# A change to a kernel

A Trainium2 kernel in raw Bass. Each change is traced through the code before it is run; then its result is given, and at the end why.

## The inputs

From the reference program:

~~~python
kernel_name = 'mk_perceiver_d2_seqx_r8_c82c2b'
~~~

The reference program's inputs, by name, type and shape:

~~~text
x: float32 [128, 32, 128]
ctx_768: float32 [128, 257, 96]
L0_xattn_Wq: float32 [128, 1024]
L0_xattn_Wk: float32 [96, 1024]
L0_xattn_Wv: float32 [96, 1024]
L0_xattn_Wo: float32 [1024, 128]
L0_xattn_bo: float32 [128]
L0_attn_Wq: float32 [128, 16, 64]
L0_attn_Wk: float32 [128, 16, 64]
L0_attn_Wv: float32 [128, 16, 64]
L0_attn_Wo: float32 [16, 64, 128]
L0_attn_proj: float32 [64, 64]
L0_attn_W1: float32 [128, 512]
L0_attn_b1: float32 [512]
L0_attn_W2: float32 [512, 128]
L0_attn_b2: float32 [128]
L0_attn_ln1_g: float32 [128]
L0_attn_ln1_b: float32 [128]
L0_attn_ln2_g: float32 [128]
L0_attn_ln2_b: float32 [128]
L0_ffn_gate_w: float32 [8, 128]
L0_ffn_w1: float32 [8, 128, 128]
L0_ffn_b1: float32 [8, 128]
L0_ffn_w2: float32 [8, 128, 128]
L0_ffn_b2: float32 [8, 128]
L0_ffn_w3: float32 [8, 128, 128]
L0_ffn_b3: float32 [8, 128]
L0_ffn_sw1: float32 [256, 128]
L0_ffn_sw2: float32 [256, 128]
L0_ffn_sw3: float32 [128, 256]
L1_xattn_q_w: float32 [128, 128]
L1_xattn_q_b: float32 [128]
L1_xattn_kv_w: float32 [96, 256]
L1_xattn_kv_b: float32 [256]
L1_xattn_proj_w: float32 [128, 128]
L1_xattn_proj_b: float32 [128]
L1_attn_Wq: float32 [128, 128]
L1_attn_Wk: float32 [128, 128]
L1_attn_Wv: float32 [128, 128]
L1_attn_Wo: float32 [128, 128]
L1_attn_bo: float32 [128]
L1_ffn_gate_w: float32 [32, 128]
L1_ffn_expert_gate: float32 [32, 64, 128]
L1_ffn_expert_up: float32 [32, 64, 128]
L1_ffn_expert_down: float32 [32, 128, 64]
L1_ffn_shared_gate_w: float32 [64, 128]
L1_ffn_shared_up_w: float32 [64, 128]
L1_ffn_shared_down_w: float32 [128, 64]
~~~

## The kernel

This version passes the check below. Parts that the changes do not touch are left out, as marked.

~~~python
from contextlib import ExitStack
import numpy as np
import concourse.bass as bass
from concourse import mybir
F32 = mybir.dt.float32
F32R = mybir.dt.float32r
ACT = mybir.ActivationFunctionType
ALU = mybir.AluOpType
AX = mybir.AxisListType
B, N, D = 128, 32, 128
P = 128
T = B * N // P
SEQ = P // N
C, CA = 96, 97
NK = 257
H = 16
HG = 4
NQ = 3
DH0 = 64
# ... lines 20 to 23 left out
FF = 512
E0, E1 = 8, 32
# ... lines 26 to 42 stand in the diff
        sb = lambda n, s: ctx.enter_context(nc.sbuf_tensor(n, s, F32))
        self.x = sb("x", [P, T, D])
        self.stats = sb("stats", [P, T, 6])
        self.mean = sb("mean", [P, T])
        self.half = sb("half", [P, 5, T])
# ... lines 48 to 50 left out
        self.ident = sb("ident", [P, P])
        self.sems = []
        self.ps = ctx.enter_context(nc.psum_tensor("ps", [P, 8, 512], F32))
    def sem(self, name):
        self.sems.append(self.nc.alloc_semaphore(name))
        return self.sems[-1]
    def clear_sems(self):
# ... lines 58 to 69 stand in the diff
    nc.vector.tensor_tensor(h[:, 0, :], col(1), col(4), ALU.add)
    nc.vector.tensor_tensor(h[:, 1, :], col(1), col(4), ALU.subtract)
    nc.vector.tensor_tensor(h[:, 2, :], col(2), col(5), ALU.add).then_inc(ln, 1)
# ... lines 73 to 75 left out
    nc.vector.tensor_scalar(h[:, 4, :], h[:, 2, :], 1.0 / D, eps, ALU.mult, ALU.add).then_inc(ln, 1)
    dve.wait_ge(ln, 2)
    nc.vector.scalar_tensor_tensor(k.var_eps[:, :], h[:, 3, :], 0.25, h[:, 4, :], ALU.mult, ALU.add).then_inc(ln, 1)
# ... lines 79 to 84 left out
def normalise(nc, k, out, t):
    return nc.vector.tensor_scalar(out, at(k.x, t), k.mean[:, bass.ds(t, 1)], k.rstd[:, bass.ds(t, 1)],
                                   ALU.subtract, ALU.mult)
def split(nc, dve, hi, lo, src, count, n):
    nc.vector.tensor_copy(hi, src).then_inc(count, 1)
    dve.wait_ge(count, n + 1)
# ... lines 91 to 95 left out
def stage_xattn(nc, k, w, ctx_q, ctx_k, ctx_l, last_mask, scratch, next_loads, x_dram, ident):
    name = "l0"
# ... lines 98 to 140 stand in the diff
            tile(0, 0, 1, first=True)
            with eng.Fori(0, (T - 4) // 2) as i:
# ... lines 143 to 148 left out
        def _(sp):
            def load_q(t, j):
# ... lines 151 to 178 stand in the diff
                    sp.dma_start(last_w[row:row + HG, :, :],
                                 scratch.rearrange("(t b) (g h d) -> b h g t d", b=SEQ, g=HG, h=HG)[b, h4]
                                 ).then_inc(lw_in, 16)
            for dst, src in next_loads:
                sp.dma_start(dst[:], src).then_inc(next_in, 16)
            with sp.Fori(1, T // 2) as i:
                for j in range(2):
                    sp.wait_ge(s_mm, 4 * (2 * i + j) - 4)
                    load_q(2 * i + j, j)
                    sp.wait_ge(o_mm, 4 * (2 * i + j) - 4)
                    load_k(2 * i + j, j)
            sp.wait_ge(next_in, 16 * len(next_loads))
        @block.tensor
# ... lines 192 to 201 stand in the diff
                pe.wait_ge(qk_in, 32)
                for h in range(H):
                    c, r = h // 2, 64 * (h % 2)
# ... lines 205 to 233 stand in the diff
                    if c == NQ - 1 and last_chunk is not None:
                        pe.wait_ge(q_sb, last_chunk)
                    for hg in range(HG):
                        r = N * hg
# ... lines 238 to 341 stand in the diff
                    nc.vector.tensor_reduce(nmax[:, par, 2 * half:2 * half + 2],
                                            ps[:, S_B + 2 * half:S_B + 2 * half + 2, 0:NK], AX.X, ALU.max,
                                            negate=True).then_inc(nm_ok, 1)
# ... lines 345 to 393 stand in the diff
                    nc.vector.nop(nofuse=True)
                nc.vector.bn_stats(at(k.stats, t), at(k.x, t)).then_inc(counted, 1)
# ... lines 396 to 402 stand in the diff
            for par in range(2):
                values(par)
            maxima(0, 0)
            dve.wait_ge(made, 4)
# ... lines 407 to 449 stand in the diff
                    for g in range(2):
                        made_a = ps[:, 2 * par + g, :].rearrange("p (r c n) -> p c r n", r=2, c=2)
                        to = A2[:, n, par:HG:2, 2 * N * g:2 * N * g + 2 * N].rearrange("p c (r m) -> p c r m", r=2)
                        last = nc.scalar.mul(to, made_a[:, :, :, N * n:N * n + N], scale)
# ... lines 454 to 478 stand in the diff
                nc.gpsimd.tensor_tensor(last_bd[:, j, :, :], last_pT[:, None, :].to_broadcast([P, SEQ, N]),
# ... lines 480 to 491 stand in the diff
    sizes = {"ka": [CA, D], "va": [CA, D], "wq": [P, D], "wo": [P, D], "hm4": [P, HG], "head_mask": [P, H], "qb": [P, 1]}
    sb = lambda n, size: ctx.enter_context(nc.sbuf_tensor(f"l1_{n}", size, F32))
    bufs = {n: sb(n, size) for n, size in sizes.items()}
    bufs["ctxl"], bufs["last_m"], bufs["ctxT"] = sb("ctxl", [CA, B]), sb("last_m", [P, SEQ]), sb("ctxT", [CA, 3, SEQ * NK])
# ... lines 496 to 498 left out
def stage_heads(nc, k, w, bufs, ctx_t, scratch, next_loads):
    name = "l1"
    with ExitStack() as ctx:
        sb = lambda n, s: ctx.enter_context(nc.sbuf_tensor(f"{name}_{n}", s, F32))
        sem = lambda n: k.sem(f"{name}_{n}")
        ps = k.ps
        scale = DH1 ** -0.5
        ka, va, wq, wo, hm4, hm, qb, ctxl, last_m, ctxT = [bufs[n] for n in (
# ... lines 507 to 510 left out
        W = sb("W", [B, H, D])
        made, v_ok, masked, w_sb = sem("made"), sem("v_ok"), sem("masked"), sem("w_sb")
        K_W, V_AT = NK - 1, NK
        kv = sb("kv", [P, 2, SEQ, 2 * NK])
        xn, xnT, qT = sb("xn", [P, D]), sb("xnT", [P, P]), sb("qT", [P, P])
        shift = sb("shift", [P, T])
        qbd = sb("qbd", [P, 2, SEQ, HG, N])
        probs = sb("probs", [P, SEQ, HG, NK])
        nmax, den, rden = sb("nmax", [P, SEQ, HG]), sb("den", [P, SEQ, HG]), sb("rden", [P, SEQ, HG])
        pT = sb("pT", [P, 2, 2, HG * P])
        last_p = sb("last_p", [P, 2, N])
        last_pT = sb("last_pT", [P, N])
        last_bd = sb("last_bd", [P, SEQ, N])
        last_w = sb("last_w", [P, T, D])
        oT = sb("oT", [P, 2, HG, SEQ, N])
        S_B, T_B, KV_B, O_B = 0, 4, 6, 7
        X_AT, Q_AT, OUT_AT = 0, P, 2 * P
        ln, sh_ok, xn_ok, xt_mm, xt_sb = sem("ln"), sem("sh_ok"), sem("xn_ok"), sem("xt_mm"), sem("xt_sb")
        q_mm, q_sb, qbd_ok, kl_ok = sem("q_mm"), sem("q_sb"), sem("qbd_ok"), sem("kl_ok")
        kv_mm, kv_sb, s_mm, nm_ok, exp_ok = sem("kv_mm"), sem("kv_sb"), sem("s_mm"), sem("nm_ok"), sem("exp_ok")
        rd_ok, norm_ok, lp_ok = sem("rd_ok"), sem("norm_ok"), sem("lp_ok")
        t_mm, pt_ok, o_mm, o_sb = sem("t_mm"), sem("pt_ok"), sem("o_mm"), sem("o_sb")
        lt_ok, last_ok, out_mm, x_ok = sem("lt_ok"), sem("last_ok"), sem("out_mm"), sem("x_ok")
        cleared, lp_set, w_out, lw_in, next_in = sem("cleared"), sem("lp_set"), sem("w_out"), sem("lw_in"), sem("next_in")
# ... lines 535 to 572 left out
            def turn_x(t):
                pe.wait_ge(xn_ok, t + 1)
                nc.tensor.transpose(ps[:, T_B, X_AT:X_AT + P], xn[:, :], k.ident[:, :]).then_inc(xt_mm, 1)
            def queries(t):
                pe.wait_ge(xt_sb, t + 1)
                nc.tensor.matmul(ps[:, T_B, Q_AT:Q_AT + P], wq[:, :], xnT[:, :], start=True, stop=True).then_inc(q_mm, 1)
# ... lines 579 to 687 left out
            def maxima(v, b, half):
                dve.wait_ge(s_mm, v + 1)
                nc.vector.tensor_reduce(nmax[:, b, 2 * half:2 * half + 2],
                                        ps[:, S_B + 2 * half:S_B + 2 * half + 2, 0:NK], AX.X, ALU.max,
                                        negate=True).then_inc(nm_ok, 1)
# ... lines 693 to 695 left out
            def moved(v, b):
                for kt in range(2):
                    dve.wait_ge(t_mm, 2 * v + kt + 1)
                    nc.vector.tensor_copy(pT[:, b % 2, kt, :], ps[:, T_B + kt, :]).then_inc(pt_ok, 1)
# ... lines 700 to 702 left out
            def residual(t):
                dve.wait_ge(out_mm, t + 1)
                xt = at(k.x, t)
                nc.vector.tensor_tensor(xt, ps[:, T_B, OUT_AT:OUT_AT + D], xt, ALU.add).then_inc(x_ok, 1)
            def count(t):
                dve.wait_ge(x_ok, t + 1)
                nc.vector.nop(nofuse=True)
                nc.vector.bn_stats(at(k.stats, t), at(k.x, t))
# ... lines 711 to 755 left out
            def normal(t):
                nc.scalar.activation(xn[:, :], at(k.x, t), ACT.Identity, bias=shift[:, bass.ds(t, 1)],
                                     scale=k.rstd[:, bass.ds(t, 1)]).then_inc(xn_ok, 1)
            def turned(t):
                act.wait_ge(xt_mm, t + 1)
                nc.scalar.copy(xnT[:, :], ps[:, T_B, X_AT:X_AT + P]).then_inc(xt_sb, 1)
# ... lines 762 to 765 left out
            def exps(v, b, half):
                act.wait_ge(nm_ok, 2 * v + half + 1)
                for hg in (2 * half, 2 * half + 1):
                    nc.scalar.activation(probs[:, b, hg, :], ps[:, S_B + hg, 0:NK], ACT.Exp,
                                         bias=nmax[:, b, hg:hg + 1], accum_out=den[:, b, hg:hg + 1]
                                         ).then_inc(exp_ok, 1)
# ... lines 772 to 849 left out
def performer_weights(nc, ctx, w):
# ... lines 851 to 854 left out
    bufs = {n: ctx.enter_context(nc.sbuf_tensor(f"enc_{n}", size, F32)) for n, size in sizes.items()}
    return bufs, [(bufs[n], w[n]) for n in sizes]
def stage_performer(nc, k, bufs, kept):
    dn = float(DH0) ** -0.25
    with ExitStack() as ctx:
        sb = lambda n, s: ctx.enter_context(nc.sbuf_tensor(f"enc_{n}", s, F32))
        ps = k.ps
# ... lines 862 to 864 left out
        w1, w2, b1, rows = [bufs[n] for n in ("w1", "w2", "b1", "rows")]
        with ExitStack() as att:
            sb = lambda n, s: att.enter_context(nc.sbuf_tensor(f"enc_{n}", s, F32))
            sbr = lambda n, s: att.enter_context(nc.sbuf_tensor(f"enc_{n}", s, F32R))
# ... lines 869 to 881 left out
            pr, pT = sb("pr", [P, H, N]), sb("pT", [P, H, N])
# ... lines 883 to 1114 left out
                def turned(g):
                    act.wait_ge(xt_mm, g + 1)
                    if g > 1:
                        act.wait_ge(xl_ok, g - 1)
                    nc.scalar.copy(xf[:, g % 2, :], ps[:, X_B + g % 2, :]).then_inc(xf_ok, 1)
# ... lines 1120 to 1172 left out
                def residual(t, j):
                    dve.wait_ge(xr_ok, t + 1)
                    dve.wait_ge(wo_mm, t + 1)
                    nc.vector.tensor_tensor(at(res, t), ps[:, BD, 0:D], xr[:, j, :], ALU.add).then_inc(res_ok, 1)
                def count(t):
                    dve.wait_ge(res_ok, t + 1)
                    nc.vector.nop(nofuse=True)
                    nc.vector.bn_stats(at(k.stats, t), at(res, t))
# ... lines 1181 to 1329 left out
                def normal(g, j):
                    for n in range(PART):
                        t = PART * g + n
                        nc.vector.tensor_scalar(n4[:, j, n, :], at(res, t), k.mean[:, bass.ds(t, 1)],
                                                k.rstd[:, bass.ds(t, 1)], ALU.subtract, ALU.mult).then_inc(n_ok, 1)
# ... lines 1335 to 1379 left out
                def turned(g, j):
                    act.wait_ge(tr_mm, g + 1)
                    nc.scalar.copy(nT[:, j, :], ps[:, T_B + j, :]).then_inc(tr_ok, 1)
# ... lines 1383 to 1480 left out
    xn, xnT = sb("xn_r", [P, 2, D]), sb("xnT_r", [P, 2, P])
    xn_ok, xt_mm, xt_sb, lg_mm = sem("xn_ok_r"), sem("xt_mm_r"), sem("xt_sb_r"), sem("lg_mm")
    ps = k.ps
# ... lines 1484 to 1509 left out
        sb = lambda n, s: ctx.enter_context(nc.sbuf_tensor(f"m0_{n}", s, F32))
        sbr = lambda n, s: ctx.enter_context(nc.sbuf_tensor(f"m0_{n}", s, F32R))
        sem = lambda n: k.sem(f"m0_{n}")
        ps = k.ps
# ... lines 1514 to 1518 left out
        wide, bias = sbr("wide", [P, 4, ED]), sbr("bias", [P, 3, ED])
        one, ones = sb("one", [P, P]), sbr("ones", [P, P])
        xs, xt, rt = sbr("xs", [P, T, 2, P]), sbr("xt", [P, 2, 2, P]), sbr("rt", [P, 2, P])
# ... lines 1522 to 1528 left out
        z, hT, g3, pr = sb("z", [P, ED]), sb("hT", [P, ED]), sb("g3", [P, ED]), sb("pr", [P, ED])
        half, quarter, y = sb("half", [P, 4 * D]), sb("quarter", [P, 2 * D]), sb("y", [P, D])
        sa, sh = sb("sa", [P, 2 * P]), sb("sh", [P, 2 * P])
        (g_in, w_in, ln, sh_set, xv_ok, xa_ok, xt_mm, xf_ok, xh_ok, xl_ok, lg_mm, st, ex_ok, rp_mm, rp_ok, rk, gain_ok) = [
            sem(n) for n in ("g_in w_in ln sh_set xv_ok xa_ok xt_mm xf_ok xh_ok xl_ok lg_mm st ex_ok rp_mm rp_ok rk "
                             "gain_ok").split()]
# ... lines 1535 to 1540 left out
        next_in, row_ok = sem("next_in"), sem("row_ok")
        H1, X3, HT, UP, ZO = 0, 2, 4, 6, 7
        X_B, L_B, R_B = 0, 2, 4
# ... lines 1544 to 1546 left out
        both = lambda pair: ps[:, pair:pair + 2, :].rearrange("p a b -> p (a b)")
# ... lines 1548 to 1666 left out
            def turned(g):
                act.wait_ge(xt_mm, g + 1)
                nc.scalar.copy(xf[:, 4 * g:4 * g + 4, :], four(X_B + g % 2)).then_inc(xf_ok, 1)
# ... lines 1670 to 1705 left out
            def normal(g):
                if g > 1:
                    dve.wait_ge(xt_mm, g - 1)
                for n in (0, 1):
                    last = normalise(nc, k, xn4[:, g % 2, n, :], 4 * g + n)
                last.then_inc(xv_ok, 1)
# ... lines 1712 to 1743 left out
            def count(t):
                dve.wait_ge(sum_ok, t + 1)
                nc.vector.nop(nofuse=True)
                nc.vector.bn_stats(at(k.stats, t), at(k.x, t))
# ... lines 1748 to 1886 left out
        sb = lambda n, s: ctx.enter_context(nc.sbuf_tensor(f"al_{n}", s, F32))
        sem = lambda n: k.sem(f"al_{n}")
        ps = k.ps
        wq, wk, wv, wo, bo, alibi, hm4 = bufs
        wide, raw = moe["wide"], (moe["wg"], moe["wu"])
        HALF = wide.shape[-1] // 2
        next_in, wh_ok = sem("next_in"), sem("wh_ok")
# ... lines 1894 to 1896 left out
        xn, xnT = sb("xn", [P, D]), sb("xnT", [P, 2, P])
# ... lines 1898 to 1900 left out
        e, pT = sb("e", [P, H, N]), sb("pT", [P, 2, H, N])
# ... lines 1902 to 1908 left out
        S_B, KQ_B, V_B, O_B, X_B = 0, 4, 5, 6, 7
# ... lines 1910 to 2000 left out
            def normal(t):
                nc.scalar.activation(xn[:, :], at(k.x, t), ACT.Identity, bias=shift[:, bass.ds(t, 1)],
                                     scale=k.rstd[:, bass.ds(t, 1)]).then_inc(xn_ok, 1)
# ... lines 2004 to 2048 left out
            def residual(t):
                dve.wait_ge(bo_ok, t + 1)
                dve.wait_ge(wo_mm, t + 1)
                xt = at(k.x, t)
                nc.vector.tensor_tensor(xt, ps[:, X_B, W_AT:W_AT + D], xt, ALU.add).then_inc(x_ok, 1)
# ... lines 2054 to 2057 left out
            def count(t):
                dve.wait_ge(x_ok, t + 2)
                nc.vector.nop(nofuse=True)
                nc.vector.bn_stats(at(k.stats, t), at(k.x, t))
# ... lines 2062 to 2099 left out
def stage_moe1(nc, k, bufs, out_dram, comb_d):
    NX, NG, NCH, RANK_OPS = E1 + 1, T // 4, E1 // 2 + 1, 14
    NV, TURN_AT, LAG = NG * NCH, 10, 2
    BLOCKS = [(0, 2), (2, 6), (6, 12), (12, NCH)]
    with ExitStack() as ctx:
        sb = lambda n, s: ctx.enter_context(nc.sbuf_tensor(f"m1_{n}", s, F32))
        sbr = lambda n, s: ctx.enter_context(nc.sbuf_tensor(f"m1_{n}", s, F32R))
        sem = lambda n: k.sem(f"m1_{n}")
        ps = k.ps
        wd, wide, gate, lower = [bufs[n] for n in ("wd", "wide", "gate", "lower")]
        xs = sbr("xs", [P, T, 2, P])
# ... lines 2111 to 2119 left out
        (ln, sh_ok, xv_ok, xa_ok, xt_mm, xf_ok, xh_ok, xl_ok, lg_mm, sg_sc, ones_ok, rk) = [sem(n) for n in (
            "ln sh_ok xv_ok xa_ok xt_mm xf_ok xh_ok xl_ok lg_mm sg_sc ones_ok rk").split()]
        (g_mm, u_mm, sg_ok, hh_ok, h_ok, dn_mm, cb_ok, ct_mm, ct_ok, ct_out, x_ok, stored) = [sem(n) for n in (
            "g_mm u_mm sg_ok hh_ok h_ok dn_mm cb_ok ct_mm ct_ok ct_out x_ok stored").split()]
        back = [sem(f"back{n}") for n in range(len(BLOCKS))]
        GU_B, CT_B, ACC = 0, 4, 6
        X_B, L_B, FIRST_B = 0, 2, 5
# ... lines 2127 to 2237 left out
            def turned(g):
                act.wait_ge(xt_mm, g + 1)
                nc.scalar.copy(turned_in(g), four(X_B + g % 2)).then_inc(xf_ok, 1)
# ... lines 2241 to 2274 left out
            def normal(g):
                if g > 1:
                    dve.wait_ge(xt_mm, g - 1)
                for n in (0, 1):
                    last = normalise(nc, k, xn4[:, g % 2, n, :], 4 * g + n)
                last.then_inc(xv_ok, 1)
# ... lines 2281 to 2378 left out
        def _(pool):
# ... lines 2380 to 2382 left out
            def weigh(v, g, c):
                rows, n = rows_of(c), block_of(c)
# ... lines 2385 to 2389 left out
                nc.gpsimd.tensor_tensor(h, h, cb[0:rows, c, :], ALU.mult).then_inc(h_ok, 1)
# ... lines 2391 to 2394 left out
def program(nc, d, out, scratch, kept, combined):
    with ExitStack() as ctx:
        k = Core(nc, ctx)
# ... lines 2398 to 2404 stand in the diff
            heads, heads_loads = heads_weights(nc, layer1, {n[3:]: a for n, a in d.items() if n.startswith("a1_")},
# ... lines 2406 to 2412 left out
def layout(v):
    f = np.float32
    rows = lambda a, n=P: np.broadcast_to(np.asarray(a), (n, np.asarray(a).shape[-1]))
    x = np.asarray(v["x"]).reshape(B * N, D)
    c = np.asarray(v["ctx_768"])
# ... lines 2418 to 2435 stand in the diff
    d["a1_wo"] = np.asarray(v["L1_xattn_proj_w"])
# ... lines 2437 to 2475 left out
    both = lambda e, sh: np.concatenate([np.asarray(v[e]).reshape(E1 * I1, D), np.asarray(v[sh])]).T
# ... lines 2477 to 2492 left out
    scratch = nc.dram_tensor("scratch", (B, H * D), F32, kind="Internal").ap()
# ... lines 2494 to 2498 left out
~~~

## The check

Each version is built for the chip and then run in the instruction-level simulator with its race detector on. The run must end, and the outputs must be finite and agree with the reference within bounds. A version can fail by a data race, a semaphore race, a deadlock, NaN or inf, wrong values, a read of memory that it has not written, or a refusal by the build. The simulator fills memory that was never written with NaN and refuses most reads of bytes that still belong to an earlier tile.

## Change 1, to the kernel above

~~~diff
--- before.py
+++ after.py
@@ -26,17 +26,6 @@
 I1 = 64
 def at(ap, t):
     return ap[:, bass.ds(t, 1), :].rearrange("p t n -> p (t n)")
-class Chain:
-    def __init__(self, eng, sem, per_tile):
-        self.eng, self.sem, self.per, self.base, self.n = eng, sem, per_tile, 0, 0
-    def tile(self, t):
-        self.base, self.n = t * self.per, 0
-    def done(self, ins):
-        self.n += 1
-        ins.then_inc(self.sem, 1)
-        self.eng.wait_ge(self.sem, self.base + self.n)
-    def end(self):
-        assert self.n == self.per, (self.n, self.per)
 class Core:
     def __init__(self, nc, ctx):
         self.nc = nc
@@ -58,12 +47,6 @@
         self.nc.clear_and_free_semaphores(self.sems)
         self.nc.all_engine_barrier()
         self.sems = []
-def add_to_x_and_count(nc, k, chain, t, psum, bias, xs=None):
-    xt = at(k.x, t)
-    chain.done(nc.vector.tensor_tensor(xt, psum, xt, ALU.add))
-    chain.done(nc.vector.tensor_tensor(xt, xt, bias, ALU.add))
-    nc.vector.nop(nofuse=True)
-    return nc.vector.bn_stats(at(k.stats, t), xt)
 def rstd_dve(nc, k, dve, ln, eps):
     col = lambda n: k.stats[:, :, n:n + 1].rearrange("p t o -> p (t o)")
     h = k.half
@@ -98,43 +81,51 @@
     with ExitStack() as ctx:
         sb = lambda n, s: ctx.enter_context(nc.sbuf_tensor(f"{name}_{n}", s, F32))
         sem = lambda n: k.sem(f"{name}_{n}")
+        ps = k.ps
+        scale = DH0 ** -0.5
+        NB = 8
         A2 = sb("A2", [P, NQ, HG, P])
-        U2 = sb("U2", [P, NQ * HG, D])
-        bo = sb("bo", [P, D])
-        W = sb("W", [B, H, D])
-        w_in = sem("w_in")
-        ps = k.ps
-        made, a_sb, ua_sb, uv_sb = sem("made"), sem("a_sb"), sem("ua_sb"), sem("uv_sb")
-        wa_sb, wv_sb, u2a_sb, u2v_sb = sem("wa_sb"), sem("wv_sb"), sem("u2a_sb"), sem("u2v_sb")
-        U = sb("U", [CA, H, D])
+        U2 = sb("U2", [P, NQ, HG, D])
+        KW = SEQ * NB * C
+        early = sb("early", [P, H // 2 * (2 * D + 2 * CA)])
+        half_h = lambda at_n, n: early[:, at_n:at_n + H // 2 * n].rearrange("p (c n) -> p c n", c=H // 2)
+        wqT, wo = half_h(0, D), half_h(H // 2 * D, D)
+        wkT, wvT = half_h(H * D, CA), half_h(H * D + H // 2 * CA, CA)
+        late = sb("late", [P, 2 * H * D])
+        W = late[:, 0:H * D].rearrange("p (h d) -> p h d", h=H)
+        U = late[0:CA, H * D:2 * H * D].rearrange("p (h d) -> p h d", h=H)
+        oT = [late[:, j * NQ * HG * P:(j + 1) * NQ * HG * P].rearrange("p (k g b n) -> p k g b n", k=NQ, g=HG, b=SEQ)
+              for j in range(2)]
         ctxl = sb("ctxl", [CA, B])
-        wqT, wkT = sb("wqT", [P, H // 2, D]), sb("wkT", [P, H // 2, CA])
-        wvT, wo = sb("wvT", [P, H // 2, CA]), sb("wo", [P, H // 2, D])
-        scale = DH0 ** -0.5
-        x_in, qk_in, vo_in = [sem(f"x_in{q}") for q in range(4)], sem("qk_in"), sem("vo_in")
         ctxQ = sb("ctxQ", [P, 2, NQ, SEQ * NK])
-        ctxK = sb("ctxK", [P, 2, SEQ * 2 * C])
+        ctxK0 = sb("ctxK", [P, KW])
+        ctxK = [a[:, 0:KW].rearrange("p (b m c) -> p b m c", b=SEQ, m=NB) for a in (ctxK0, early)]
         xn = sb("xn", [P, D])
         xnT = sb("xnT", [P, P])
         q1 = sb("q1", [P, 2, NQ, SEQ, HG * N])
-        probs = sb("probs", [P, SEQ, HG, NK])
+        probs = sb("probs", [P, 2, HG, NK])
+        pn = sb("pn", [P, 2, HG, NB * N])
         nmax, den, rden = sb("nmax", [P, SEQ, HG]), sb("den", [P, SEQ, HG]), sb("rden", [P, SEQ, HG])
-        pT = sb("pT", [P, 2, HG * P])
+        pT = sb("pT", [P, 2, HG, NB, N])
         last_p = sb("last_p", [P, 2, N])
         last_pT = sb("last_pT", [P, N])
         last_bd = sb("last_bd", [P, 2, SEQ, N])
         last_m = sb("last_m", [P, SEQ])
         last_w = sb("last_w", [P, T, D])
-        oT = sb("oT", [P, 2, NQ * HG, SEQ, N])
-        S_B, T_B, A_B, O_B, X_AT = 0, 4, 6, 7, NQ * P
+        S_B, W_B = 0, 4
+        Q_B, Y_B, X_B = S_B, W_B, W_B + 1
+        parts = {1: range(0, 3), 2: range(3, 6), 3: range(6, NQ * HG)}
+        made, ua_sb, uv_sb, a_sb = sem("made"), sem("ua_sb"), sem("uv_sb"), sem("a_sb")
+        wa_sb, wv_sb, u2a_sb, u2v_sb = sem("wa_sb"), sem("wv_sb"), sem("u2a_sb"), sem("u2v_sb")
+        w_in, qk_in, vo_in = sem("w_in"), sem("qk_in"), sem("vo_in")
+        x_in = [sem(f"x_in{q}") for q in range(4)]
         ln, xn_ok, xt_mm, xt_sb = sem("ln"), sem("xn_ok"), sem("xt_mm"), sem("xt_sb")
         q_mm, q_sb, s_mm, nm_ok = sem("q_mm"), sem("q_sb"), sem("s_mm"), sem("nm_ok")
-        exp_ok, norm_ok, t_mm = sem("exp_ok"), sem("norm_ok"), sem("t_mm")
-        pt_a, pt_v, o_mm, o_sb = sem("pt_a"), sem("pt_v"), sem("o_mm"), sem("o_sb")
-        out_mm, x_ok, steps, last_ok = sem("out_mm"), sem("x_ok"), sem("steps"), sem("last_ok")
+        exp_ok, rd_ok, norm_ok, pt_ok = sem("exp_ok"), sem("rd_ok"), sem("norm_ok"), sem("pt_ok")
+        o_mm, oa_sb, ov_sb = sem("o_mm"), sem("oa_sb"), sem("ov_sb")
+        out_mm, x_ok, last_ok = sem("out_mm"), sem("x_ok"), sem("last_ok")
         m_in, cleared, w_out, lw_in = sem("m_in"), sem("cleared"), sem("w_out"), sem("lw_in")
-        counted = sem("counted")
-        next_in, rd_ok, lp_ok, lp_set, lt_ok = sem("next_in"), sem("rd_ok"), sem("lp_ok"), sem("lp_set"), sem("lt_ok")
+        counted, next_in, lp_ok, lp_set, lt_ok = sem("counted"), sem("next_in"), sem("lp_ok"), sem("lp_set"), sem("lt_ok")
         ctx_in = [sem("ctx_in0"), sem("ctx_in1")]
         block = ctx.enter_context(nc.Block())
         def tiles(eng, tile):
@@ -151,28 +142,29 @@
                 sp.dma_start(ctxQ[:, j, :, :].rearrange("p c n -> p (c n)"), ctx_q[bass.ds(t, 1), :, :].rearrange(
                     "t c n -> c (t n)")).then_inc(ctx_in[j], 16)
             def load_k(t, j):
-                sp.dma_start(ctxK[:, j, :], ctx_k[bass.ds(t, 1), :, :].rearrange(
+                sp.dma_start((ctxK0, early)[j][:, 0:KW], ctx_k[bass.ds(t, 1), :, :].rearrange(
                     "t c n -> c (t n)")).then_inc(ctx_in[j], 16)
-            sp.dma_start(wqT[:], w["wqT"]).then_inc(qk_in, 16)
-            sp.dma_start(wkT[:], w["wkT"]).then_inc(qk_in, 16)
+            sp.dma_start(wqT, w["wqT"]).then_inc(qk_in, 16)
+            sp.dma_start(wkT, w["wkT"]).then_inc(qk_in, 16)
             for q in range(4):
                 sp.dma_start(k.x[:, q * T // 4:(q + 1) * T // 4, :], x_dram.rearrange(
                     "(q t p) d -> q p t d", q=4, p=P)[q]).then_inc(x_in[q], 16)
-            sp.dma_start(wvT[:], w["wvT"]).then_inc(vo_in, 16)
-            sp.dma_start(wo[:], w["wo"]).then_inc(vo_in, 16)
+            sp.dma_start(wvT, w["wvT"]).then_inc(vo_in, 16)
+            sp.dma_start(wo, w["wo"]).then_inc(vo_in, 16)
             sp.dma_start(k.ident[:, :], ident).then_inc(w_in, 16)
             load_q(0, 0)
             sp.dma_start(ctxl[:], ctx_l).then_inc(w_in, 16)
-            sp.dma_start(bo[:], w["bo"]).then_inc(w_in, 16)
             load_k(0, 0)
             sp.dma_start(last_m[:, :], last_mask).then_inc(m_in, 16)
             load_q(1, 1)
-            load_k(1, 1)
             sp.wait_ge(wa_sb, 2)
             sp.wait_ge(wv_sb, 2)
-            sp.dma_start(scratch, W[:, :, :].rearrange("p h d -> p (h d)")).then_inc(w_out, 16)
+            sp.dma_start(scratch, W.rearrange("p h d -> p (h d)")).then_inc(w_out, 16)
+            sp.wait_ge(made, 5)
+            load_k(1, 1)
             sp.wait_ge(w_out, 16)
             sp.wait_ge(cleared, 1)
+            sp.dma_start(last_w[SEQ * HG:SEQ * HG + 1, :, :], w["bo"]).then_inc(lw_in, 16)
             for h4 in range(HG):
                 for b in range(SEQ):
                     row = N * h4 + HG * b
@@ -192,10 +184,10 @@
         def _(pe):
             def turn_x(t):
                 pe.wait_ge(xn_ok, t + 1)
-                nc.tensor.transpose(ps[:, O_B, X_AT:X_AT + P], xn[:, :], k.ident[:, :]).then_inc(xt_mm, 1)
-            def queries(c):
+                nc.tensor.transpose(ps[:, X_B, 0:P], xn[:, :], k.ident[:, :]).then_inc(xt_mm, 1)
+            def queries(c, bank=Q_B):
                 for h in range(HG):
-                    last_i = nc.tensor.matmul(ps[:, T_B + 1, h * P:h * P + P], A2[:, c, h, :], xnT[:, :],
+                    last_i = nc.tensor.matmul(ps[:, bank, h * P:h * P + P], A2[:, c, h, :], xnT[:, :],
                                               start=True, stop=True)
                 last_i.then_inc(q_mm, 1)
             def make_queries():
@@ -205,29 +197,30 @@
                     last_i = nc.tensor.matmul(ps[:, 2 * (h % 2) + c // 4, (c % 4) * P:(c % 4) * P + CA],
                                               wqT[r:r + 64, c, :], wkT[r:r + 64, c, :], start=True, stop=True)
                 last_i.then_inc(made, 1)
-            def make_values(half):
+            def make_values(half, bank):
                 for h in range(8 * half, 8 * half + 8):
                     c, r = h // 2, 64 * (h % 2)
-                    last_i = nc.tensor.matmul(ps[0:CA, T_B + 2 * (h % 2), (c % 4) * P:(c % 4) * P + P],
+                    last_i = nc.tensor.matmul(ps[0:CA, bank + 2 * (h % 2), (c % 4) * P:(c % 4) * P + P],
                                               wvT[r:r + 64, c, :], wo[r:r + 64, c, :], start=True, stop=True)
                 last_i.then_inc(made, 1)
             def make_last():
-                pe.wait_ge(uv_sb, 2)
                 for g in range(HG):
-                    last_i = nc.tensor.matmul(ps[:, T_B + g, :], ctxl[:, :], U[:, HG * g:HG * g + HG, :],
+                    last_i = nc.tensor.matmul(ps[:, W_B + g, :], ctxl[:, :], U[:, HG * g:HG * g + HG, :],
                                               start=True, stop=True)
                 last_i.then_inc(made, 1)
             def make_chunks():
                 pe.wait_ge(wa_sb, 2)
                 pe.wait_ge(wv_sb, 2)
                 pe.nop(nofuse=True)
-                for h in range(H):
-                    c, q, i, r = h // 2, 64 * (h % 2), h % HG, N * (h // HG)
+                for g in range(HG):
+                    for i in range(NQ):
+                        c, q = 2 * g + i // 2, 64 * (i % 2)
+                        nc.tensor.matmul(ps[0:C, W_B + i, g * D:g * D + D], wvT[q:q + 64, c, 0:C], wo[q:q + 64, c, :],
+                                         start=True, stop=True)
+                for g in range(HG):
                     for n in range(NQ):
-                        bank = T_B + 2 * (i % 2) + n // 2
-                        at_n = (2 * (n % 2) + i // 2) * D
-                        last_i = nc.tensor.matmul(ps[r:r + N, bank, at_n:at_n + D], wvT[q:q + 64, c, N * n:N * n + N],
-                                                  wo[q:q + 64, c, :], start=True, stop=True)
+                        last_i = nc.tensor.matmul(ps[C:P, W_B + n, g * D:g * D + D], wvT[64:P, 2 * g + 1, N * n:N * n + N],
+                                                  wo[64:P, 2 * g + 1, :], start=True, stop=True)
                 last_i.then_inc(made, 1)
             def scores(b, j, last_chunk=None):
                 for c in range(NQ):
@@ -238,104 +231,99 @@
                         last_i = nc.tensor.matmul(ps[:, S_B + hg, 0:NK], q1[r:r + N, j, c, b, :],
                                                   ctxQ[r:r + N, j, c, b * NK:b * NK + NK], start=c == 0, stop=c == NQ - 1)
                 last_i.then_inc(s_mm, 1)
-            def sum_heads(n, j, t):
-                if n == 0:
-                    pe.wait_ge(o_sb, 4 * t + 5)
-                    pe.wait_ge(x_ok, t + 1)
-                for i in range(HG * n, HG * n + HG):
-                    nc.tensor.matmul(ps[:, A_B, 0:D], oT[:, j, i, :, :].rearrange("c b n -> c (b n)"), U2[:, i, :],
-                                     start=i == 0, stop=False)
-                if n == NQ - 1:
-                    pe.wait_ge(lw_in, 16 * HG * SEQ)
+            def weigh_ctx(v, b, j):
+                pe.wait_ge(pt_ok, v + 1)
+                pe.wait_ge(oa_sb, v + 1)
+                pe.wait_ge(ov_sb, v + 1)
+                pe.nop(nofuse=True)
+                for m in range(NB):
+                    for h in range(HG):
+                        r = N * h
+                        last_i = nc.tensor.matmul(ps[0:C, W_B + h, 0:P], ctxK[j][r:r + N, b, m, :], pT[r:r + N, b % 2, :, m, :],
+                                                  start=m == 0, stop=m == NB - 1)
+                last_i.then_inc(o_mm, 1)
+            def sum_heads(t, j, items, end):
+                for i in items:
+                    n, g = i // HG, i % HG
+                    last_i = nc.tensor.matmul(ps[:, Y_B, 0:D], oT[j][:, n, g, :, :].rearrange("p b n -> p (b n)"),
+                                              U2[:, n, g, :], start=i == items[0], stop=not end and i == items[-1])
+                if end:
+                    pe.wait_ge(lw_in, 16 * (HG * SEQ + 1))
                     pe.wait_ge(last_ok, t + 1)
                     pe.nop(nofuse=True)
-                    nc.tensor.matmul(ps[:, A_B, 0:D], last_bd[:, j, :, :].rearrange("p b n -> p (b n)"),
-                                     at(last_w, t), start=False, stop=True).then_inc(out_mm, 1)
-            def turn_probs(t, b, has_query):
-                u = 4 * t + b
-                pe.wait_ge(norm_ok, u + 1)
-                if has_query:
-                    pe.wait_ge(q_sb, NQ * t + NQ + b)
-                for kt in range(2):
-                    for hg in range(HG):
-                        last_i = nc.tensor.transpose(ps[:, T_B + kt, hg * P:hg * P + P],
-                                                     probs[:, b, hg, kt * P:kt * P + P], k.ident[:, :])
-                    last_i.then_inc(t_mm, 1)
-            def weigh_ctx(v, b, j):
-                pe.wait_ge(pt_a, v + 1)
-                pe.wait_ge(pt_v, v + 1)
-                pe.wait_ge(o_sb, v + 1)
-                for c in range(NQ):
-                    for kt in range(2):
-                        at_k = (b * 2 + kt) * C + N * c
-                        for hg in range(HG):
-                            last_i = nc.tensor.matmul(ps[N * hg:N * hg + N, O_B, c * P:c * P + P],
-                                                      ctxK[:, j, at_k:at_k + N], pT[:, kt, P * hg:P * hg + P],
-                                                      start=kt == 0, stop=kt == 1)
-                last_i.then_inc(o_mm, 1)
+                    last_i = nc.tensor.matmul(ps[:, Y_B, 0:D], last_bd[:, j, :, :].rearrange("p b n -> p (b n)"),
+                                              at(last_w, t), start=False, stop=True)
+                last_i.then_inc(out_mm, 1)
             def tile(t, j, fills, first=False, x_after=True, last=False):
                 for b in range(SEQ):
                     u = 4 * t + b
                     start_unit = first and b == 0
-                    has_query = not last and b > 0
-                    has_x = not last and b == 0
-                    if has_query:
-                        pe.wait_ge(pt_v, u)
-                        queries(b - 1)
-                    if has_x:
-                        if not first:
-                            pe.wait_ge(o_sb, u)
-                        turn_x(t + 1)
                     if b < SEQ - 1:
+                        if not last:
+                            pe.wait_ge(q_sb, NQ * t + NQ + b)
                         pe.wait_ge(exp_ok, 4 * u + 4)
                         scores(b + 1, j)
                     elif not last:
-                        pe.wait_ge(q_sb, NQ * t + 2 * NQ - 1)
+                        pe.wait_ge(q_sb, NQ * t + 2 * NQ)
                         pe.wait_ge(ctx_in[1 - j], 32 * fills)
                         pe.wait_ge(exp_ok, 4 * u + 4)
-                        scores(0, 1 - j, last_chunk=NQ * t + 2 * NQ)
-                    if has_x:
-                        pe.wait_ge(xt_sb, t + 2)
+                        scores(0, 1 - j)
                     if start_unit:
                         make_chunks()
                         pe.wait_ge(u2a_sb, 2)
-                        pe.wait_ge(u2v_sb, 2)
-                    if not start_unit:
+                        pe.wait_ge(u2v_sb, 1)
+                        turn_x(1)
+                    else:
+                        if b == (1 if first else 0) and not last:
+                            pe.wait_ge(xt_sb, t + 2)
+                        if not first:
+                            pe.wait_ge(x_ok, 3 * t - 2 + max(b - 1, 0))
                         weigh_ctx(u - 1, (b - 1) % SEQ, j if b else 1 - j)
-                    turn_probs(t, b, has_query)
-                    if b < NQ and not first:
-                        sum_heads(b, 1 - j, t - 1)
+                    if b < NQ and not last:
+                        if start_unit:
+                            pe.wait_ge(xt_sb, 2)
+                        pe.wait_ge(exp_ok, 4 * u + 5)
+                        queries(b)
+                    if b > 0 and not first:
+                        pe.wait_ge(oa_sb, 4 * t + 1)
+                        pe.wait_ge(ov_sb, u + 1)
+                        sum_heads(t - 1, 1 - j, parts[b], b == SEQ - 1)
+                    if b == SEQ - 1 and x_after:
+                        pe.wait_ge(ov_sb, u + 1)
+                        turn_x(t + 2)
             make_queries()
             pe.wait_ge(vo_in, 32)
-            make_values(0)
-            pe.wait_ge(w_in, 48)
+            make_values(0, W_B)
+            pe.wait_ge(w_in, 32)
             turn_x(0)
             pe.wait_ge(ua_sb, 2)
-            make_values(1)
+            make_values(1, S_B)
             pe.wait_ge(xt_sb, 1)
             for c in range(NQ):
                 pe.wait_ge(a_sb, 2 * c + 2)
-                if c:
-                    pe.wait_ge(q_sb, c)
-                queries(c)
+                if c == 2:
+                    pe.wait_ge(q_sb, 1)
+                queries(c, (W_B + 3, X_B)[c % 2])
+            pe.wait_ge(uv_sb, 2)
             pe.wait_ge(q_sb, NQ)
             pe.wait_ge(ctx_in[0], 32)
             scores(0, 0)
             make_last()
-            pe.wait_ge(wv_sb, 2)
             tiles(pe, tile)
+            pe.wait_ge(x_ok, 3 * T - 2)
             weigh_ctx(4 * T - 1, SEQ - 1, (T - 1) % 2)
-            for n in range(NQ):
-                sum_heads(n, (T - 1) % 2, T - 1)
+            pe.wait_ge(oa_sb, 4 * T + 1)
+            pe.wait_ge(ov_sb, 4 * T + 1)
+            sum_heads(T - 1, (T - 1) % 2, range(NQ * HG), True)
         @block.vector
         def _(dve):
             def turned(t):
                 dve.wait_ge(xt_mm, t + 1)
-                nc.vector.tensor_copy(xnT[:, :], ps[:, O_B, X_AT:X_AT + P]).then_inc(xt_sb, 1)
+                nc.vector.tensor_copy(xnT[:, :], ps[:, X_B, 0:P]).then_inc(xt_sb, 1)
             def moved(v, b, j):
                 dve.wait_ge(o_mm, v + 1)
-                nc.vector.tensor_copy(oT[:, j, :, b, :], ps[:, O_B, 0:NQ * P].rearrange("c (h n) -> c h n", n=N)
-                                      ).then_inc(o_sb, 1)
+                nc.vector.tensor_copy(oT[j][0:C, :, :, b, :], ps[0:C, W_B:W_B + NQ, 0:P].rearrange(
+                    "c k (g n) -> c k g n", n=N)).then_inc(ov_sb, 1)
             def maxima(u, par):
                 dve.wait_ge(s_mm, u + 1)
                 for half in range(2):
@@ -345,49 +333,59 @@
             def inverse(u, b):
                 dve.wait_ge(exp_ok, 4 * u + 4)
                 nc.vector.reciprocal(rden[:, b, :], den[:, b, :]).then_inc(rd_ok, 1)
+            def turn_probs(u, b):
+                dve.wait_ge(norm_ok, u + 1)
+                nc.vector.transpose(pT[:, b % 2, :, :, :].rearrange("p g m n -> p (g m n)"),
+                                    pn[:, b % 2, :, :].rearrange("p g n -> p (g n)")).then_inc(pt_ok, 1)
             def turn_last(t, j):
                 dve.wait_ge(lp_ok, 4 * t + 4)
                 nc.vector.transpose(last_pT[:, :], last_p[:, j, :]).then_inc(lt_ok, 1)
-            def chunk(par, n):
-                many = 2 - n
-                return nc.vector.tensor_copy(
-                    U2[:, :, :].rearrange("p (n i) d -> p n i d", n=NQ)[:, 2 * n:2 * n + many, par:HG:2, :],
-                    ps[:, T_B + 2 * par + n, 0:2 * many * D].rearrange("p (n c m) -> p n c m", n=many, c=2))
-            def residual(t):
-                dve.wait_ge(out_mm, t + 1)
-                add_to_x_and_count(nc, k, chain, t, ps[:, A_B, 0:D], bo[:, :]).then_inc(x_ok, 1)
+            def residual(n, t):
+                dve.wait_ge(out_mm, n + 1)
+                xt = at(k.x, t)
+                nc.vector.tensor_tensor(xt, ps[:, Y_B, 0:D], xt, ALU.add).then_inc(x_ok, 1)
+            def count(n, t):
+                dve.wait_ge(x_ok, n + 2)
+                nc.vector.nop(nofuse=True)
+                nc.vector.bn_stats(at(k.stats, t), at(k.x, t))
             def tile(t, j, fills, first=False, x_after=True, last=False):
-                chain.tile(0 if first else 2 * t - 2)
                 for b in range(SEQ):
                     u = 4 * t + b
-                    if b == 0 and not last:
-                        turned(t + 1)
-                    if b < SEQ - 1 or not last:
-                        maxima(u + 1, (b + 1) % SEQ)
-                    if b == 2 and x_after:
-                        normalise(nc, k, xn[:, :], t + 2).then_inc(xn_ok, 1)
-                    if not (first and b == 0):
-                        moved(u - 1, (b - 1) % SEQ, j if b else 1 - j)
+                    has_s = b < SEQ - 1 or not last
                     if b == 0 and not first:
                         turn_last(t - 1, 1 - j)
+                    if has_s:
+                        maxima(u + 1, (b + 1) % SEQ)
                     if first and b == 0:
                         dve.wait_ge(made, 5)
-                        for n in range(2):
-                            chunk(1, n).then_inc(u2v_sb, 1)
-                    dve.wait_ge(t_mm, 2 * u + 2)
-                    nc.vector.tensor_copy(pT[:, 1, :], ps[:, T_B + 1, :]).then_inc(pt_v, 1)
-                    if b < SEQ - 1 or not last:
+                        nc.vector.tensor_copy(U2[:, 1, :, :], ps[:, W_B + 1, :].rearrange("p (g d) -> p g d", g=HG)
+                                              ).then_inc(u2v_sb, 1)
+                        turned(1)
+                        dve.wait_ge(w_out, 16)
+                    else:
+                        moved(u - 1, (b - 1) % SEQ, j if b else 1 - j)
+                    turn_probs(u, b)
+                    if has_s:
                         inverse(u + 1, (b + 1) % SEQ)
-                    if b == NQ - 1 and not first:
-                        residual(t - 1)
+                    if b > 0 and not first:
+                        residual(3 * t - 4 + b, t - 1)
+                        if b == SEQ - 1:
+                            count(3 * t - 1, t - 1)
+                    if b == 0 and x_after:
+                        normalise(nc, k, xn[:, :], t + 2).then_inc(xn_ok, 1)
+                    if b == SEQ - 1 and x_after:
+                        turned(t + 2)
             def values(par):
-                nc.vector.tensor_copy(U[:, 8 + par:16:2, :], ps[0:CA, T_B + 2 * par, :].rearrange(
+                nc.vector.tensor_copy(U[:, 8 + par:16:2, :], ps[0:CA, S_B + 2 * par, :].rearrange(
                     "p (c n) -> p c n", c=4)).then_inc(uv_sb, 1)
             def last_values(g):
-                nc.vector.tensor_copy(W[:, HG * g:HG * g + HG, :], ps[:, T_B + g, :].rearrange(
+                nc.vector.tensor_copy(W[:, HG * g:HG * g + HG, :], ps[:, W_B + g, :].rearrange(
                     "p (c n) -> p c n", c=HG)).then_inc(wv_sb, 1)
             dve.sem_inc(x_ok, 1)
+            dve.sem_inc(ov_sb, 1)
             nc.vector.memset(last_p[:, :, :], 0.0).then_inc(lp_set, 1)
+            dve.wait_ge(lp_set, 1)
+            nc.vector.memset(last_p[0:N, :, SEQ * HG:SEQ * HG + 1], 1.0).then_inc(lp_set, 1)
             for t in range(T):
                 if t % (T // 4) == 0:
                     dve.wait_ge(x_in[4 * t // T], 16)
@@ -396,7 +394,6 @@
             dve.wait_ge(counted, T)
             rstd_dve(nc, k, dve, ln, EPS_LN)
             normalise(nc, k, xn[:, :], 0).then_inc(xn_ok, 1)
-            chain = Chain(dve, steps, 1)
             turned(0)
             normalise(nc, k, xn[:, :], 1).then_inc(xn_ok, 1)
             dve.wait_ge(made, 3)
@@ -407,43 +404,49 @@
             for g in (3, 0):
                 last_values(g)
             inverse(0, 0)
-            dve.sem_inc(o_sb, 1)
             tiles(dve, tile)
             moved(4 * T - 1, SEQ - 1, (T - 1) % 2)
             turn_last(T - 1, (T - 1) % 2)
-            residual(T - 1)
+            residual(3 * T - 3, T - 1)
+            count(3 * T - 3, T - 1)
         @block.scalar
         def _(act):
-            def exps(u, par):
+            def exps(u, par, again=True):
+                if again:
+                    act.wait_ge(lp_ok, u - 1)
                 for hg in range(HG):
                     if hg % 2 == 0:
                         act.wait_ge(nm_ok, 2 * u + hg // 2 + 1)
-                    nc.scalar.activation(probs[:, par, hg, :], ps[:, S_B + hg, 0:NK], ACT.Exp,
+                    nc.scalar.activation(probs[:, par % 2, hg, :], ps[:, S_B + hg, 0:NK], ACT.Exp,
                                          bias=nmax[:, par, hg:hg + 1], accum_out=den[:, par, hg:hg + 1]
                                          ).then_inc(exp_ok, 1)
-            def chunk(par, n):
-                many = 2 - n
-                return nc.scalar.copy(
-                    U2[:, :, :].rearrange("p (n i) d -> p n i d", n=NQ)[:, 2 * n:2 * n + many, par:HG:2, :],
-                    ps[:, T_B + 2 * par + n, 0:2 * many * D].rearrange("p (n c m) -> p n c m", n=many, c=2))
-            def queries(n, j, i):
+            def queries(n, j, i, bank=Q_B):
                 act.wait_ge(q_mm, n + 1)
                 nc.scalar.copy(q1[:, j, i, :, :].rearrange("c b (h n) -> c h b n", h=HG),
-                                      ps[:, T_B + 1, :].rearrange("c (h b n) -> c h b n", h=HG, b=SEQ)
-                                      ).then_inc(q_sb, 1)
+                               ps[:, bank, :].rearrange("c (h b n) -> c h b n", h=HG, b=SEQ)).then_inc(q_sb, 1)
+            def moved(v, b, j):
+                act.wait_ge(o_mm, v + 1)
+                for n in range(NQ):
+                    last = nc.scalar.copy(oT[j][C:P, n, :, b, :], ps[N * n:N * n + N, W_B + NQ, 0:P].rearrange(
+                        "c (g n) -> c g n", n=N))
+                last.then_inc(oa_sb, 1)
             def tile(t, j, fills, first=False, x_after=True, last=False):
                 for b in range(SEQ):
                     u = 4 * t + b
-                    if b and not last:
-                        queries(NQ * t + NQ + b - 1, 1 - j, b - 1)
+                    start_unit = first and b == 0
                     if b < SEQ - 1 or not last:
-                        exps(u + 1, (b + 1) % SEQ)
-                    if first and b == 0:
+                        exps(u + 1, (b + 1) % SEQ, again=not start_unit)
+                    if start_unit:
                         act.wait_ge(made, 5)
-                        for n in range(2):
-                            chunk(0, n).then_inc(u2a_sb, 1)
-                    act.wait_ge(t_mm, 2 * u + 1)
-                    nc.scalar.copy(pT[:, 0, :], ps[:, T_B, :]).then_inc(pt_a, 1)
+                        for n in (0, 2):
+                            nc.scalar.copy(U2[:, n, :, :], ps[:, W_B + n, :].rearrange("p (g d) -> p g d", g=HG)
+                                           ).then_inc(u2a_sb, 1)
+                        act.wait_ge(w_out, 16)
+                    if b < NQ and not last:
+                        queries(NQ * t + NQ + b, 1 - j, b)
+                    if not start_unit:
+                        moved(u - 1, (b - 1) % SEQ, j if b else 1 - j)
+            act.sem_inc(oa_sb, 1)
             act.wait_ge(made, 1)
             for n in range(NQ):
                 for par in range(2):
@@ -454,25 +457,27 @@
                     last.then_inc(a_sb, 1)
             act.wait_ge(made, 2)
             for par in range(2):
-                nc.scalar.copy(U[:, par:8:2, :], ps[0:CA, T_B + 2 * par, :].rearrange("p (c n) -> p c n", c=4)
+                nc.scalar.copy(U[:, par:8:2, :], ps[0:CA, W_B + 2 * par, :].rearrange("p (c n) -> p c n", c=4)
                                ).then_inc(ua_sb, 1)
             rstd_act(nc, k, act, ln)
             for i in range(NQ):
-                queries(i, 0, i)
-            exps(0, 0)
+                queries(i, 0, i, (W_B + 3, X_B)[i % 2])
+            exps(0, 0, again=False)
             act.wait_ge(made, 4)
             for g in (1, 2):
-                nc.scalar.copy(W[:, HG * g:HG * g + HG, :], ps[:, T_B + g, :].rearrange("p (c n) -> p c n", c=HG)
+                nc.scalar.copy(W[:, HG * g:HG * g + HG, :], ps[:, W_B + g, :].rearrange("p (c n) -> p c n", c=HG)
                                ).then_inc(wa_sb, 1)
             tiles(act, tile)
+            moved(4 * T - 1, SEQ - 1, (T - 1) % 2)
         @block.gpsimd
         def _(pool):
-            def normal(u, b, j):
+            def normal(u, b, j, again):
                 pool.wait_ge(rd_ok, u + 1)
-                pr = probs[:, b, :, 0:NK - 1]
-                nc.gpsimd.tensor_tensor(pr, pr, rden[:, b, :, None].to_broadcast([P, HG, NK - 1]),
-                                        ALU.mult).then_inc(norm_ok, 1)
-                nc.gpsimd.tensor_tensor(last_p[:, j, HG * b:HG * b + HG], probs[:, b, :, NK - 1], rden[:, b, :],
+                if again:
+                    pool.wait_ge(pt_ok, u - 1)
+                nc.gpsimd.tensor_tensor(pn[:, b % 2, :, :], probs[:, b % 2, :, 0:NK - 1],
+                                        rden[:, b, :, None].to_broadcast([P, HG, NK - 1]), ALU.mult).then_inc(norm_ok, 1)
+                nc.gpsimd.tensor_tensor(last_p[:, j, HG * b:HG * b + HG], probs[:, b % 2, :, NK - 1], rden[:, b, :],
                                         ALU.mult).then_inc(lp_ok, 1)
             def spread_last(t, j):
                 pool.wait_ge(lt_ok, t + 1)
@@ -480,12 +485,12 @@
                                         last_m[:, :, None].to_broadcast([P, SEQ, N]), ALU.mult).then_inc(last_ok, 1)
             def tile(t, j, fills, first=False, x_after=True, last=False):
                 for b in range(SEQ):
-                    normal(4 * t + b, b, j)
+                    normal(4 * t + b, b, j, again=not first or b > 1)
                     if b == 0 and not first:
                         spread_last(t - 1, 1 - j)
             nc.gpsimd.memset(last_w[:, :, :], 0.0).then_inc(cleared, 1)
             pool.wait_ge(m_in, 16)
-            pool.wait_ge(lp_set, 1)
+            pool.wait_ge(lp_set, 2)
             tiles(pool, tile)
             spread_last(T - 1, (T - 1) % 2)
 def heads_weights(nc, ctx, w, ctx_t, ctx_l, last_mask):
@@ -2398,7 +2403,7 @@
         with ExitStack() as layer0:
             enc, enc_loads = performer_weights(nc, layer0, {n[2:]: a for n, a in d.items() if n.startswith("e_")})
             stage_xattn(nc, k, {n[3:]: a for n, a in d.items() if n.startswith("a0_")},
-                        d["ctx_q"], d["ctx_k"], d["ctx_l"], d["last_mask"], scratch, enc_loads, d["x"], d["ident"])
+                        d["ctx_q"], d["ctx_k"], d["ctx_l"], d["last_mask1"], scratch, enc_loads, d["x"], d["ident"])
             stage_performer(nc, k, enc, kept)
         k.clear_sems()
         with ExitStack() as layer1:
@@ -2418,18 +2423,18 @@
     ca = np.concatenate([c, np.ones((B, NK, 1), f)], axis=2).reshape(T, SEQ, NK, CA)
     ctx_t = ca.transpose(0, 3, 1, 2).reshape(T, CA, SEQ * NK)[:, :C]
     ctx_q = np.tile(ctx_t.reshape(T, NQ, N, SEQ * NK).transpose(0, 2, 1, 3), (1, HG, 1, 1)).reshape(T, P, NQ * SEQ * NK)
-    ctx_k = ca[:, :, :256, :C].reshape(T, SEQ, 2, P, C).transpose(0, 3, 1, 2, 4).reshape(T, P, SEQ * 2 * C)
+    ctx_k = ca[:, :, :256, :C].reshape(T, SEQ, 8, N, C).transpose(0, 3, 1, 2, 4).reshape(T, N, SEQ * 8 * C)
+    ctx_k = np.tile(ctx_k, (1, HG, 1))
     ctx_l = ca[:, :, 256].reshape(B, CA).T
     last_mask = np.tile(np.repeat(np.eye(2 * SEQ, SEQ, dtype=f), HG, axis=0), (HG, 1))
     pad = lambda a: np.concatenate([a, np.zeros((a.shape[0], 1), f)], axis=1)
     two = lambda a: a.reshape(H // 2, P, a.shape[1]).transpose(1, 0, 2)
-    d = {"x": x, "ident": np.eye(P, dtype=f), "ctx_t": ctx_t, "ctx_q": ctx_q, "ctx_k": ctx_k, "ctx_l": ctx_l,
-         "last_mask": last_mask}
+    d = {"x": x, "ident": np.eye(P, dtype=f), "ctx_t": ctx_t, "ctx_q": ctx_q, "ctx_k": ctx_k, "ctx_l": ctx_l}
     d["a0_wqT"] = two(np.asarray(v["L0_xattn_Wq"]).T)
     d["a0_wkT"] = two(pad(np.asarray(v["L0_xattn_Wk"]).T))
     d["a0_wvT"] = two(pad(np.asarray(v["L0_xattn_Wv"]).T))
     d["a0_wo"] = two(np.asarray(v["L0_xattn_Wo"]))
-    d["a0_bo"] = rows(v["L0_xattn_bo"])
+    d["a0_bo"] = np.tile(np.asarray(v["L0_xattn_bo"])[None, None], (1, T, 1))
     kv = np.concatenate([np.asarray(v["L1_xattn_kv_w"]), np.asarray(v["L1_xattn_kv_b"])[None]], axis=0)
     d["a1_ka"], d["a1_va"] = kv[:, :D], kv[:, D:]
     d["a1_wq"] = np.asarray(v["L1_xattn_q_w"])
~~~

### Trace

1. Hunks in order, without judgement.
- `Chain` and `add_to_x_and_count` go.
- Buffers: `early` holds wqT, wo, wkT, wvT and later ctxK of parity 1. `late` holds W, U and later both oT. `pn` is new, probs drops to two slots, pT becomes [P,2,4,8,32].
- Banks: scores 0-3, `Q_B`=0, outputs 4-7, `Y_B`=4, `X_B`=5.
- Semaphores: pt_ok, oa_sb and ov_sb replace pt_a, pt_v, t_mm, o_sb and steps.
- SP: `load_k(1, 1)` moves behind `made` 5, and bo goes to last_w row 16.
- PE: new make_chunks, weigh_ctx, sum_heads and tile.
- DVE: transposes probabilities, three residuals per tile, separate count.
- ACT: new moved, queries from bank 0.
- Pool: writes pn.
- Host: ctx_k tiled by 32 rows, bo as [1,T,D], `last_mask1` used in layer 0.

2. Space. New elements: A2 1536, U2 1536, early 3600, late 4096, ctxQ 6168, ctxK 3072, q1 3072, probs 2056, pn 2048, pT 2048, last_w 4096, and small ones. This is about 136 KB per partition, slightly below the old sum of about 139 KB. KW = 4·8·96 = 3072 fits in 3600. The two oT end at 3072 of 4096. The early slices start at 0, 1024, 2048 and 2824 and end at 3600, without overlap.

3. Does `load_k(1, 1)` overwrite weights still in use? The last readers of wvT and wo are in make_chunks, whose last matmul raises made to 5. SP has `sp.wait_ge(made, 5)`, and earlier readers precede it on PE, whose matmuls complete in program order. PE needs ctx_in[1] ≥ 32 only at b=3 of tile 0, after make_chunks, so no cycle forms.

4. Do oT writes hit W or U too early? W's last reader is the scratch DMA. U's last reader is make_last (made 4). DVE and ACT each wait made 5 and then w_out 16 in the first unit, and only then reach any `moved`. Both regions are free.

5. Prologue banks. make_queries fills 0-3. make_values(0) fills 4 and 6, turn_x(0) uses 5. make_values(1) uses 0 and 2 after ua_sb 2, which ACT raises after its A2 copies. Queries use 7, 5, 7: bank 5 follows `xt_sb` 1, and the second use of 7 follows q_sb 1. scores(0) follows uv_sb 2 and q_sb 3. make_last uses 4-7, whose readers are covered by ua_sb, xt_sb and q_sb. The `uv_sb` wait removed from make_last now stands before scores(0). The `wv_sb` wait removed before tiles stays in make_chunks.

6. make_chunks. For i=0,1,2 the row tiles start at 0, 64, 0 and write banks 4, 5, 6 at partitions 0:96. The second loop uses row tile 64 into banks 4-6 at 96:128. Can two row tiles collide in bank 4? The Trainium skill's PSUM page measures the error for two row tiles in one bank × quadrant. Here the quadrants differ (0-2 against 3). Its quoted vendor guide is stricter, at bank level, so some risk stays. Each matmul starts and stops alone, so no partial sum is lost. Head 4g+n lands in rows 0:96 of U2[:, n, g], and chunk n of head 4g+3 in rows 96:128.

7. Layout of weigh_ctx. The 32×32 block transpose sends pn[32h+q, g, 32m+j] to pT[32h+j, g, m, q]. Host ctx_k puts key 32m+j on partition 32h+j. The product for head 4g+h goes to bank 4+h, one row tile per bank, start at m=0 and stop at m=7. DVE moves banks 4-6 into rows 0:96. ACT moves bank 7's quadrant n to rows 96:128 of slot n, matching U2. K=32 and M=96 start at legal partitions, and ACT's writes start at 96.

8. Bank 0 shared by scores and queries. At unit u PE waits exp_ok 4u+5, which is hg 0 of unit u+1, and that ACT read follows nm_ok of the half covering banks 0-1. Then queries writes bank 0. The next scores waits q_sb 3t+3+b; after b queries of this tile the count is exactly that. At b=3 it waits 3t+6. The counts agree.

9. Banks 4 and 5. x_ok starts at 1 and reaches 3t-2 before tile t. weigh_ctx waits 3t-2, 3t-2, 3t-1, 3t at b=0..3. With t=1: 1, 1, 2, 3, and residuals n=0,1,2 raise it to 2, 3, 4. The next tile waits 4. sum_heads waits ov_sb u+1, i.e. moved(u-1) done (initial increment plus u), so bank 4 is unread. turn_x(t+2) waits ov_sb u+1 before bank 5, and the following weigh_ctx waits xt_sb t+3. Tile 0 waits xt_sb 2 before queries.

10. Three residuals read and write the same x on DVE. The second waits out_mm, raised after PE waited the first's x_ok, so the read-after-write is fenced. count waits x_ok 3t+1. At the end: x_ok 3T-2=94, weigh_ctx(127), oa/ov 129, out_mm 94, residual(93), count waits 95. All reachable.

11. Slot reuse. exps(v) waits lp_ok v-1, covering pool's reading of v-2, so v=2 waits 1. pn at u waits pt_ok u-1. pT at u is written after moved(u-1) saw o_mm u, so weigh_ctx(u-2) is finished. oT[j] of tile t is first written after o_mm 4t+1, behind PE's sum_heads of tile t-2. rden at v is protected through exps(v). xn is rewritten at b=0, after turned(t+1) saw the transpose. xnT is rewritten after xt_mm t+3, behind the queries.

12. Deadlock check of a middle unit. ACT runs exps(u+1), queries, moved(u-1). PE runs scores(u+1), weigh_ctx(u-1), queries, sum_heads. DVE runs maxima, moved, turn_probs(u), inverse(u+1), residual. pt_ok u and oa_sb u come from the previous unit, and norm_ok u+1 needs rd_ok u+1, also from the previous unit. No cycle. SP's loads at s_mm and o_mm 4t-4 fit both parities.

13. Bias. last_p[0:32, :, 16] is set to 1 after lp_set 1, and pool waits 2. The transpose gives last_pT row 16 = 1, and last_w row 16 gets bo after `cleared`. lw_in waits 16·17. The product needs ones in row 16 of the mask. `last_mask1`'s definition is in lines left out. It is the mask name that survives while `last_mask` is still computed, and layer 1's `stage_heads` holds no bo buffer, which fits such a row. Bias enters once, in the `end` group.

14. Weighing. No printed wait or count fails. Open points are the unseen `last_mask1` and mixed row tiles in banks 4 and 6. The riskiest new access is bank 4, shared by outputs and Y, closed by `pe.wait_ge(x_ok, 3 * t - 2 + max(b - 1, 0))` and `pe.wait_ge(ov_sb, u + 1)`. The forecast is a pass.

Verdict before the run: it passes the check (chance of passing: 82 in 100).

### Result

The version passed the check. It also gave the right result on a Trainium2 chip.

## Why change 1 passed

A near version failed with a data race:

~~~text
PsumBankConflict: PSUM bank conflict (core 0): DVE READ(ps) and the earlier PE WRITE(ps) both use PSUM bank 5, partitions 0-31, and nothing orders them: the earlier instruction is PE instruction #98 and engine DVE is only synchronized with PE instructions through #97.
Prior Instruction I-264 :  PE Matmult wait:S[l0_xn_ok]>=2 out=[dt.float32@ps_set+2560:[[4096, 128], [1, 128]]] in=[dt.float32@ident_set:[[128, 128], [1, 128]], dt.float32@l0_xn_set:[[128, 128], [1, 128]]] start_tensor_calc=True stop_tensor_calc=True is_transpose=True tile_size=(128, 128) tile_position=(0, 0)  update:S[l0_xt_mm]++1
[cut]
~~~

From that version to this one:

~~~diff
--- before.py
+++ after.py
@@ -271,7 +271,7 @@
                     if start_unit:
                         make_chunks()
-                        turn_x(1)
                         pe.wait_ge(u2a_sb, 2)
                         pe.wait_ge(u2v_sb, 1)
+                        turn_x(1)
                     else:
                         if b == (1 if first else 0) and not last:
~~~

The weakest place is bank 5 in the first unit, since `X_B` is `W_B + 1`. `make_chunks()` leaves chunk 1 there. DVE waits `made` 5 and copies it to `U2[:, 1, :, :]`, and `turn_x(1)` then writes the transpose into the same bank. The passing version puts `pe.wait_ge(u2v_sb, 1)` before `turn_x(1)`, and only that copy raises `u2v_sb`.

The near version called `turn_x(1)` straight after `make_chunks()`. Its message names a transpose that waits `l0_xn_ok` 2 and writes at `ps_set+2560`, which is 5·512, so bank 5. DVE was synchronized only through PE #97, likely the last chunk matmul that raises `made`, and the transpose is #98. The message does not identify the DVE read. It is likely the `U2` copy, because `turned(1)` first waits `xt_mm` 2.

The rule comes from the message, and the Trainium skill's PSUM page agrees: two engines on one bank and quadrant must be ordered. In this order the transpose could also overwrite chunk 1 before it is copied. The near version on a chip: not run.

The trace in hindsight. The forecast was right. The trace is incomplete at the deciding spot: step 5 ends before the first unit, and step 9 checks `turn_x(t+2)` and "Tile 0 waits xt_sb 2 before queries", but no step sets `turn_x(1)` against DVE's `U2` copy from bank 5. Step 14 named bank 4 as the riskiest access; its two waits hold. Recounted and correct: x_ok 94 and 95, oa/ov 129, `lw_in` 16·17, KW 3072, `early` 3600. Step 13 rested on a guess about `last_mask1`, defined in left-out lines; the pass supports a row with ones. Step 6's doubt about two row tiles in banks 4 and 6, in different quadrants, raised no error in the simulator, and the chip run gave the right result.

To carry over. When a change gives one PSUM bank two uses, check at the one-off first unit too, not only in the steady loop, that the engine writing the new use waits for the other engine's read of the old contents before it issues the write.
